# A change to a kernel

A Trainium2 kernel in raw Bass. Each change is traced through the code before it is run; then its result is given, and at the end why.

## The inputs

From the reference program:

~~~python
kernel_name = 'mk_xattn_seq_d2_seqx_r4_96f1b7'
~~~

The reference program's inputs, by name, type and shape:

~~~text
x: float32 [8, 256, 256]
ctx_1024: float32 [8, 256, 256]
L0_xattn_mmha_wq: float32 [256, 256]
L0_xattn_mmha_wq_b: float32 [256]
L0_xattn_mmha_wk: float32 [256, 256]
L0_xattn_mmha_wk_b: float32 [256]
L0_xattn_mmha_wv: float32 [256, 256]
L0_xattn_mmha_wv_b: float32 [256]
L0_xattn_mmha_wo: float32 [256, 256]
L0_xattn_mmha_wo_b: float32 [256]
L0_xattn_mha_wq: float32 [256, 256]
L0_xattn_mha_wq_b: float32 [256]
L0_xattn_mha_wk: float32 [256, 256]
L0_xattn_mha_wk_b: float32 [256]
L0_xattn_mha_wv: float32 [256, 256]
L0_xattn_mha_wv_b: float32 [256]
L0_xattn_mha_wo: float32 [256, 256]
L0_xattn_mha_wo_b: float32 [256]
L0_xattn_ln1_g: float32 [256]
L0_xattn_ln1_b: float32 [256]
L0_xattn_ln2_g: float32 [256]
L0_xattn_ln2_b: float32 [256]
L0_xattn_ln3_g: float32 [256]
L0_xattn_ln3_b: float32 [256]
L0_xattn_ffn_w1: float32 [256, 1024]
L0_xattn_ffn_b1: float32 [1024]
L0_xattn_ffn_w2: float32 [1024, 256]
L0_xattn_ffn_b2: float32 [256]
L1_xattn_sa_wq: float32 [256, 256]
L1_xattn_sa_bq: float32 [256]
L1_xattn_sa_wk: float32 [256, 256]
L1_xattn_sa_bk: float32 [256]
L1_xattn_sa_wv: float32 [256, 256]
L1_xattn_sa_bv: float32 [256]
L1_xattn_sa_wo: float32 [256, 256]
L1_xattn_sa_bo: float32 [256]
L1_xattn_ca_wq: float32 [256, 256]
L1_xattn_ca_bq: float32 [256]
L1_xattn_ca_wk: float32 [256, 256]
L1_xattn_ca_bk: float32 [256]
L1_xattn_ca_wv: float32 [256, 256]
L1_xattn_ca_bv: float32 [256]
L1_xattn_ca_wo: float32 [256, 256]
L1_xattn_ca_bo: float32 [256]
L1_xattn_ln1_g: float32 [256]
L1_xattn_ln1_b: float32 [256]
L1_xattn_ln2_g: float32 [256]
L1_xattn_ln2_b: float32 [256]
L1_xattn_ln3_g: float32 [256]
L1_xattn_ln3_b: float32 [256]
L1_xattn_router_w: float32 [256, 8]
L1_xattn_router_b: float32 [8]
L1_xattn_e_w1: float32 [8, 256, 1024]
L1_xattn_e_b1: float32 [8, 1024]
L1_xattn_e_w2: float32 [8, 1024, 256]
L1_xattn_e_b2: float32 [8, 256]
~~~

## The kernel

This version passes the check below. Parts that the changes do not touch are left out, as marked.

~~~python
from contextlib import ExitStack
import numpy as np
import concourse.bass as bass
from concourse import mybir
F32 = mybir.dt.float32
F32R = mybir.dt.float32r
BF16 = mybir.dt.bfloat16
U32 = mybir.dt.uint32
I32 = mybir.dt.int32
ALU = mybir.AluOpType
ACT = mybir.ActivationFunctionType
AX_X = mybir.AxisListType.X
P = 128
B, S, D = 8, 256, 256
H, DK = 16, 16
FF, E = 1024, 8
TILES = S // P
KC = D // P
FC = FF // P
HPC = H // KC
LANES = 4
TURNS = B // LANES
CALLS = 4
NCALL = CALLS * LANES
ALL_TILES = B * TILES
# ... lines 26 to 28 left out
GROUP = 256
GT = GROUP // P
TOP = 2
REGION = 2 * B * S
EXPERT_TILES = REGION // GROUP
SLOT_TILES = (TOP * B * S + E * (GROUP - 1)) // GROUP
assert SLOT_TILES % 2 == 1
PAIRS = SLOT_TILES // 2
PLACES = SLOT_TILES + 2
# ... lines 38 to 40 left out
LAG = {"scalar": {"ctx": 1, "T": 0.5, "q": 1, "k": 1, "v": 1, "out_T": 0.5, "up": 0.7, "head": 0.3, "shift": 0.5, "final_T": 0.5},
       "vector": {"max": 0.5, "q": 1.7, "k": 1.7, "wo": 1.2, "down": 2, "turn": 0.5, "out": 0.6, "ln": 1.3, "apply": 3, "router": 0.5},
       "gpsimd": {"T": 1, "ln": 1.4},
       "sync": {"ctx": 2, "q": 2, "k": 2, "shift": 1, "store": 1}}
MAX_PACE = 0.75
CAUSAL = (True, False, True, False)
def plan_slot(s):
    steps = []
    if 0 <= s - 3 < NCALL:
        c, lane = divmod(s - 3, LANES)
        steps += [(0.9, "weigh", lane, (c, 3)), (1.3, "out", lane, (c, 1)), (2.5, "turn", lane, c), (3.5, "out_T", lane, c), (5, "wo", lane, c)]
        if c == 1:
            steps += [(5.5, "ln", lane, FFN), (5.5, "apply", lane, FFN), (9.2, "T", lane, FFN)]
            steps += [(10.2 + j, "up", lane, j) for j in range(FC // 2)]
# ... lines 55 to 73 left out
    if 0 <= s - 1 < NCALL:
        c, lane = divmod(s - 1, LANES)
        steps += [(MAX_PACE * h, "max", lane, (c, h)) for h in range(H)]
        steps += [(MAX_PACE * H + 1.4, "shift", lane, c)]
# ... lines 78 to 93 left out
USES = {"ctx": 1, "T": 1, "q": 1, "k": 1, "v": 1, "shift": 1, "turn": 2, "out_T": 1, "wo": 1, "up": 1, "down": 1, "final_T": 1, "router": 1, "rank": 1}
# ... lines 95 to 102 left out
def build(nc, t, out):
    with ExitStack() as ctx:
        def sb(name, shape, dt=F32):
            return ctx.enter_context(nc.sbuf_tensor(name, shape, dt))
        x_rows = nc.dram_tensor("x_rows", [B, S, D], F32).ap()
        slots_x = nc.dram_tensor("slots_x", [X_TILES * GROUP, D], F32).ap()
# ... lines 109 to 117 left out
def attention_part(nc, t, x_rows, slots_x, zeros, ident, minus_half, eps, top, slot_of, next_slot):
    with ExitStack() as ctx:
        def sb(name, shape, dt=F32):
            return ctx.enter_context(nc.sbuf_tensor(name, shape, dt))
        def ring(n, name, shape, dt=F32):
# ... lines 123 to 125 left out
        def sem(name):
            return ctx.enter_context(nc.semaphore(name))
        wq = [sb(f"wq{c}", [P, KC, D]) for c in range(CALLS)]
        wk = [sb(f"wk{c}", [P, KC, D]) for c in range(CALLS)]
        wv = [sb(f"wv{c}", [P, KC, D]) for c in range(CALLS)]
        wo = [sb(f"wo{c}", [P, KC, D]) for c in range(CALLS)]
        w1 = sb("w1", [P, KC, FF])
        w2 = sb("w2", [P, FC, D])
        bq = sb("bq", [P, CALLS, KC])
        bk = sb("bk", [P, CALLS, KC])
        b1 = sb("b1", [P, FC])
        bv = sb("bv", [P, CALLS, KC])
        bo = sb("bo", [P, CALLS, D])
        b2 = sb("b2", [P, D])
# ... lines 140 to 143 left out
        gain = {k: sb(f"gain_{k}", [P, D]) for k in post}
        shift = {k: sb(f"shift_{k}", [P, D]) for k in post}
# ... lines 146 to 148 left out
        x = ring(LANES, "x", [P, TILES, D])
# ... lines 150 to 153 left out
        ctx_in = ring(2, "ctx_in", [P, TILES, D])
        h = ring(2, "h", [P, TILES, D])
# ... lines 156 to 161 left out
        before = sb("before", [P, P], BF16)
# ... lines 163 to 177 left out
        o = sb("o", [P, TILES, D])
        oT = sb("oT", [P, KC, S])
        hidden = sb("hidden", [P, FC, S])
# ... lines 181 to 184 left out
        centred = sb("centred", [P, TILES, D])
# ... lines 186 to 199 left out
        work_full = sem("work_full")
# ... lines 201 to 232 left out
        stored = sem("stored")
        def nth(it, kind, lane, arg):
# ... lines 235 to 263 left out
        def _(sp):
            def rows_of(src, it, lane):
                return src.rearrange("b (t p) d -> p (b t) d", p=P)[:, bass.ds((it * LANES + lane) * TILES, TILES), :]
# ... lines 267 to 278 left out
            for w, name in ((w1, "L0_xattn_ffn_w1"), (w2, "L0_xattn_ffn_w2")):
                sp.dma_start(w[:], t[name].rearrange("(k p) n -> p k n", p=P)).then_inc(loaded_ffn, 16)
            sp.wait_ge(consts, 1)
            sp.dma_start(slots_x[E * REGION:E * REGION + GROUP, :].rearrange("(g p) d -> p g d", p=P), zeros[:].unsqueeze(1).to_broadcast([P, GT, D])).then_inc(zeroed, 16)
            def stack_q(it, lane, c):
                buf = (c * LANES + lane) % 3
                sp.wait_ge(q_hi_ready, nth(it, "q", lane, c))
                for half in range(KC):
                    for row in (0, 2 * DK):
                        at = half * 64 + row
                        sp.dma_start(q_stack[buf][at:at + DK].bitcast(F32), q_hi[:, half, :].bitcast(F32)).then_inc(stacked[buf], 16)
                rows = q_stack[buf][3 * DK:3 * DK + 65:64].bitcast(F32)
                sp.dma_start(rows, zeros[0:2].unsqueeze(1).to_broadcast([2, HPC, S])).then_inc(stacked[buf], 16)
                sp.wait_ge(q_lo_ready, nth(it, "q", lane, c))
                for half in range(KC):
                    at = half * 64 + DK
                    sp.dma_start(q_stack[buf][at:at + DK].bitcast(F32), q_lo[:, half, :].bitcast(F32)).then_inc(stacked[buf], 16)
            def stack_k(it, lane, c):
                buf = (c * LANES + lane) % 3
                sp.wait_ge(k_hi_ready, nth(it, "k", lane, c))
                for half in range(KC):
                    for row in (0, DK):
                        at = half * 64 + row
                        sp.dma_start(k_stack[buf][at:at + DK].bitcast(F32), k_hi[:, half, :].bitcast(F32)).then_inc(stacked[buf], 16)
                sp.wait_ge(k_lo_ready, nth(it, "k", lane, c))
                for half in range(KC):
                    at = half * 64 + 2 * DK
                    sp.dma_start(k_stack[buf][at:at + DK].bitcast(F32), k_lo[:, half, :].bitcast(F32)).then_inc(stacked[buf], 16)
            def stack_shift(it, lane, c):
                sp.wait_ge(shift_T_ready, nth(it, "shift", lane, c))
                buf = (c * LANES + lane) % 3
                rows = q_stack[buf][3 * DK:3 * DK + 65:64].bitcast(F32)
                sp.dma_start(rows, neg_max_T[:].bitcast(F32)).then_inc(shift_stacked[buf], 16)
            def next_context(it, lane, _):
                sp.wait_ge(ctx_T_ready, nth(it, "ctx", lane, 0))
                if lane < 2:
                    load_context(it, lane + 2)
                else:
                    load_context((it + 1) % TURNS, lane - 2)
            def store(it, lane, _):
                sp.wait_ge(work_full, filled(it, "final_T", lane, FINAL))
                sp.dma_start(rows_of(x_rows, it, lane), x[lane][:]).then_inc(stored, 16)
            def load(it, lane, when):
                if when == "late":
                    sp.wait_ge(x_free[lane - 2], it + FREE_AT_FIRST)
                    load_x(it, lane)
                else:
                    sp.wait_ge(scattered[lane], SCATTER * (it + 1))
                    load_x((it + 1) % TURNS, lane)
            with sp.Fori(0, TURNS) as it:
                run(it, {"ctx": next_context, "q": stack_q, "k": stack_k, "shift": stack_shift, "store": store, "load": load}, LAG["sync"])
            sp.wait_ge(zeroed, 16)
            for lane in (0, 1):
                sp.wait_ge(x_in[lane], 16 * (TURNS + 1))
            for lane in range(LANES):
                sp.wait_ge(scattered[lane], SCATTER * TURNS)
            for i in range(2):
                sp.wait_ge(ctx_loaded[i], 16 * (2 * TURNS + 1))
        @block.gpsimd
        def _(pool):
            pool.memset(ident[:], 0.0)
            pool.memset(minus_half[:], -0.5)
            pool.memset(eps[:], EPS)
            pool.memset(mask_qk[:], 0.0)
            pool.memset(mask_kq[:], 0.0)
            pool.memset(ident_b[:], 0.0)
            pool.memset(zeros[:], 0.0)
            pool.memset(ones[:], 1.0)
            pool.iota(iota_e[:], pattern=[[1, E]], base=0, channel_multiplier=0, allow_small_or_imprecise_dtypes=True)
            pool.iota(next_slot[:], pattern=[[REGION, E]], base=0, channel_multiplier=0, allow_small_or_imprecise_dtypes=True)
            for buf in v:
                pool.memset(buf[:], 1.0)
            pool.memset(k_stack[2][:].bitcast(F32), 1.0)
            pool.memset(q_stack[2][:].bitcast(F32), 0.0)
            pool.drain()
            for m in (ident, ident_b):
                pool.affine_select(out=m[:], in_=m[:], compare_op=ALU.not_equal, fill=1.0, base=0, pattern=[[-1, P]], channel_multiplier=1)
            pool.affine_select(out=before[:], in_=ones[:], compare_op=ALU.is_gt, fill=0.0, base=0, pattern=[[1, P]], channel_multiplier=-1)
            pool.affine_select(out=mask_qk[:], in_=mask_qk[:], compare_op=ALU.is_ge, fill=MASKED, base=0, pattern=[[-1, P]], channel_multiplier=1)
            pool.affine_select(out=mask_kq[:], in_=mask_kq[:], compare_op=ALU.is_ge, fill=MASKED, base=0, pattern=[[1, P]], channel_multiplier=-1)
            pool.drain()
            pool.sem_inc(consts, 1)
            def inverse_root(it, lane, stage):
                pool.wait_ge(var_ready, nth(it, "ln", lane, stage))
                pool.tensor_tensor(var_eps[:], mean_var[:, :, 1], eps[:], ALU.add)
                pool.drain()
                pool.tensor_tensor(rstd[:], var_eps[:], minus_half[:], ALU.pow).then_inc(rstd_ready, 1)
            pool.wait_ge(loaded_rows, 16 * FIRST_ROWS)
            def add_bias(it, lane, stage):
                if stage == 1 and lane == 0:
                    pool.wait_ge(loaded_rest, 16 * REST_ROWS)
                pool.wait_ge(work_full, filled(it, "T", lane, stage))
                row = b2[:] if stage == FFN else bo[:, stage, :]
                pool.tensor_tensor(x[lane][:], x[lane][:], row.unsqueeze(1).to_broadcast([P, TILES, D]), ALU.add).then_inc(x_biased, 1)
            def scatter(it, lane, stage):
                pool.wait_ge(slots_ready, nth(it, "rank", lane, stage))
                pool.sem_inc(gate, 1)
                for i in range(TILES):
                    for j in range(TOP):
                        pool.indirect_dma_start(slots_x, bass.IndirectOffsetOnAxis(ap=slots[lane][:, j, i:i + 1], axis=0), x[lane][:, i, :], None).then_inc(scattered[lane], 16)
            def free_x(it, lane, _):
                pool.wait_ge(scattered[lane], SCATTER * (it + 1))
# ... lines 381 to 384 left out
        def _(pe):
# ... lines 386 to 400 left out
            def rows_T(it, lane, stage):
# ... lines 402 to 404 left out
                else:
                    pe.wait_ge(h_ready, nth(it, "ln", lane, stage))
# ... lines 407 to 414 left out
            def project_q(it, lane, c):
                pe.wait_ge(reordered, c + 1)
                pe.wait_ge(hT_ready, nth(it, "T", lane, c))
                project(it, "q", lane, c, wq, hT[lane % 2])
            def project_k(it, lane, c):
                if not CAUSAL[c]:
                    pe.wait_ge(ctx_T_ready, nth(it, "ctx", lane, 0))
                project(it, "k", lane, c, wk, hT[lane % 2] if CAUSAL[c] else cT[lane])
            def project_rows(it, kind, lane, arg, w, src, chunks):
                dst = take(it, kind, lane, arg)
                for i in range(TILES):
                    for k in range(chunks):
                        last = pe.matmul(dst[:, i * D:(i + 1) * D], src[:, k, i * P:(i + 1) * P], w[:, k, :], start=(k == 0), stop=(k == chunks - 1))
# ... lines 428 to 445 left out
            def shift_T(it, lane, c):
# ... lines 447 to 449 left out
                dst = take(it, "shift", lane, c)
# ... lines 451 to 468 left out
            def weigh_values(it, lane, arg):
# ... lines 470 to 472 left out
                if g == 0:
                    pe.wait_ge(v_ready, nth(it, "v", lane, c))
# ... lines 475 to 493 left out
            def out_T(it, lane, c):
                pe.wait_ge(o_ready, nth(it, "turn", lane, c))
                transpose_rows(take(it, "out_T", lane, c), o).then_inc(work_full, 1)
            def out_project(it, lane, c):
                pe.wait_ge(oT_ready, nth(it, "out_T", lane, c))
                project_rows(it, "wo", lane, c, wo[c], oT, KC)
            def final_T(it, lane, stage):
                pe.wait_ge(h_ready, nth(it, "ln", lane, stage))
                transpose_rows(take(it, "final_T", lane, stage), x[lane]).then_inc(work_full, 1)
            def router(it, lane, stage):
                pe.wait_ge(final_T_ready, nth(it, "final_T", lane, stage))
# ... lines 505 to 509 left out
            def rank(it, lane, stage):
                pe.wait_ge(both_ready, nth(it, "router", lane, stage))
# ... lines 512 to 514 left out
            def up(it, lane, j):
                if j == 0:
                    pe.wait_ge(loaded_ffn, 16 * 2)
                    pe.wait_ge(hT_ready, nth(it, "T", lane, FFN))
# ... lines 519 to 524 left out
            def down(it, lane, _):
                pe.wait_ge(hidden_ready, nth(it, "up", lane, FC // 2 - 1))
                project_rows(it, "down", lane, FFN, w2, hidden, FC)
            with pe.Fori(0, TURNS) as it:
                run(it, {"ctx": ctx_T, "T": rows_T, "q": project_q, "k": project_k, "v": project_v, "max": scores_for_max,
                             "shift": shift_T, "head": scores, "weigh": weigh_values, "turn": turn, "out_T": out_T, "wo": out_project, "up": up, "down": down,
                         "final_T": final_T, "router": router, "rank": rank}, {})
        @block.scalar
        def _(act):
            def load_biases(c, done):
# ... lines 535 to 540 left out
                act.dma_start(bo[:, c, :], t[biases[c].format("o")].partition_broadcast(P)).then_inc(done, 16)
# ... lines 542 to 551 left out
            for k, name in post.items():
                act.dma_start(gain[k][:], t[name + "_g"].partition_broadcast(P)).then_inc(loaded_rest, 16)
                act.dma_start(shift[k][:], t[name + "_b"].partition_broadcast(P)).then_inc(loaded_rest, 16)
            with nc.allow_non_contiguous_dma(reason="1024 biases"):
                act.dma_start(b1[:], t["L0_xattn_ffn_b1"].rearrange("(f p) -> p f", p=P)).then_inc(loaded_rest, 16)
            act.dma_start(b2[:], t["L0_xattn_ffn_b2"].partition_broadcast(P)).then_inc(loaded_rest, 16)
            act.dma_start(router_w[:], t["L1_xattn_router_w"].rearrange("(k p) n -> p k n", p=P)).then_inc(loaded_rest, 16)
            act.dma_start(router_b[:], t["L1_xattn_router_b"].partition_broadcast(P)).then_inc(loaded_rest, 16)
# ... lines 560 to 590 left out
            def shift_T(it, lane, c):
                act.wait_ge(work_full, filled(it, "shift", lane, c))
                act.activation(neg_max_T[:], bank("shift", lane, c)[0:H, 0:S], ACT.Copy).then_inc(shift_T_ready, 1)
                act.drain()
                act.sem_inc(freed("shift", lane, c), 1)
# ... lines 596 to 607 left out
            def up(it, lane, j):
                act.wait_ge(work_full, filled(it, "up", lane, j))
                for m in range(2):
                    f = 2 * j + m
                    act.activation(hidden[:, f, :], bank("up", lane, j)[:, m * S:(m + 1) * S], ACT.Relu, bias=b1[:, f:f + 1])
                act.drain()
                act.sem_inc(freed("up", lane, j), 1)
# ... lines 615 to 623 left out
            with act.Fori(0, TURNS) as it:
                run(it, {"ctx": ctx_T, "v": values, "T": rows_T, "q": hi_part("q", q_hi, bq, q_hi_ready), "k": hi_part("k", k_hi, bk, k_hi_ready),
                              "shift": shift_T, "head": exps, "out_T": out_T, "up": up, "final_T": final_T}, LAG["scalar"])
        @block.vector
        def _(dve):
# ... lines 629 to 654 left out
            def apply_norm(it, lane, stage):
                src = x[lane]
                if stage in post:
                    for i in range(TILES):
                        dve.scalar_tensor_tensor(out=centred[:, i, :], in0=src[:, i, :], scalar=mean_var[:, i, 0:1], in1=gain[stage][:], op0=ALU.subtract, op1=ALU.mult)
                    dve.drain()
                dve.wait_ge(rstd_ready, nth(it, "ln", lane, stage))
                for i in range(TILES):
                    if stage in post:
                        last = dve.scalar_tensor_tensor(out=src[:, i, :], in0=centred[:, i, :], scalar=rstd[:, i:i + 1], in1=shift[stage][:], op0=ALU.mult, op1=ALU.add)
                    else:
                        last = dve.tensor_scalar(h[lane % 2][:, i, :], src[:, i, :], mean_var[:, i, 0:1], rstd[:, i:i + 1], ALU.subtract, ALU.mult)
                last.then_inc(h_ready, 1)
                dve.drain()
            def lo_part(kind, hi, dst, bias, hi_ready, ready):
                def step(it, lane, c):
                    if c == 1 and lane == 0:
                        dve.wait_ge(loaded_rest, 16 * REST_ROWS)
                    dve.wait_ge(hi_ready, nth(it, kind, lane, c))
                    for half in range(KC):
                        dve.scalar_tensor_tensor(out=dst[:, half, :], in0=bank(kind, lane, c)[:, half * S:(half + 1) * S], scalar=bias[:, c, half:half + 1],
                                                 in1=hi[:, half, :].bitcast(F32), op0=ALU.add, op1=ALU.subtract)
# ... lines 677 to 706 left out
            def residual(it, kind, lane, arg, stage):
                dve.wait_ge(work_full, filled(it, kind, lane, arg))
                dve.wait_ge(x_biased, nth(it, "T", lane, stage))
# ... lines 710 to 712 left out
            def choose(it, lane, stage):
# ... lines 714 to 722 left out
                dve.tensor_copy(top[:, bass.ds((it * LANES + lane) * TILES, TILES), :], ordered[:])
# ... lines 724 to 731 left out
            def give_slots(it, lane, stage):
# ... lines 733 to 747 left out
                dve.tensor_copy(slot_of[:, :, bass.ds((it * LANES + lane) * TILES, TILES)], slot_f[:])
            with dve.Fori(0, TURNS) as it:
                run(it, {"ln": norm, "apply": apply_norm, "q": lo_part("q", q_hi, q_lo, bq, q_hi_ready, q_lo_ready), "k": lo_part("k", k_hi, k_lo, bk, k_hi_ready, k_lo_ready),
                              "max": row_max, "out": copy_out, "turn": normalise,
                              "wo": lambda it, lane, c: residual(it, "wo", lane, c, c),
                              "down": lambda it, lane, _: residual(it, "down", lane, FFN, FFN),
                          "router": choose, "rank": give_slots}, LAG["vector"])
def count_residuals():
    place, n = {}, 0
    for _, kind, lane, arg in STEPS:
        if kind in ("wo", "down"):
            place[kind, lane, arg] = n
            n += 1
    return place
X_PLACE = count_residuals()
def moe_part(nc, t, out, x_rows, slots_x, zeros, ident, minus_half, top, slot_of, next_slot):
    with ExitStack() as ctx:
        def sb(name, shape, dt=F32):
            return ctx.enter_context(nc.sbuf_tensor(name, shape, dt))
        def two(name, shape, dt=F32):
            return [sb(f"{name}{i}", shape, dt) for i in range(2)]
        def sem(name):
            return ctx.enter_context(nc.semaphore(name))
        x_all = sb("x_all", [P, ALL_TILES, D])
        b1 = sb("e_b1", [P, E, FC])
        gain = sb("ln3_gain", [P, D])
        shift = sb("ln3_shift", [P, D])
        iota_e = sb("iota_e", [P, E])
        iota_s = sb("iota_s", [P, PLACES])
        counts = sb("counts", [P, E])
        free_slot = sb("free_slot", [P, E], I32)
        tiles_i = sb("tiles_i", [P, E], I32)
        tiles_f = sb("tiles_f", [P, E])
        ends = [sb(f"ends{i}", [P, E]) for i in range(2)]
        past = sb("past", [P, PLACES, E])
        tiles_past = sb("tiles_past", [P, PLACES, E])
        passed = sb("passed", [P, PLACES])
        start = sb("start", [P, PLACES])
        source_f = sb("source_f", [P, PLACES])
        tile_expert = sb("tile_expert", [P, PLACES], I32)
        tile_source = sb("tile_source", [P, PLACES], I32)
        picks = TOP * ALL_TILES
        gap = sb("gap", [P, ALL_TILES, E])
        total = sb("total", [P, ALL_TILES])
        ratio = sb("ratio", [P, ALL_TILES])
        share = sb("share", [P, ALL_TILES, TOP])
        picked_f = sb("picked_f", [P, picks])
        expert_i = sb("expert_i", [P, picks], U32)
        expert_f = sb("expert_f", [P, picks])
        moved = sb("moved", [P, E])
# ... lines 798 to 804 stand in the diff
        b2_e = two("e_b2_", [P, D])
        rows = two("rows", [P, GT, D])
        rows_hi, rows_lo = two("rows_hi", [P, KC, GROUP], F32R), two("rows_lo", [P, KC, GROUP], F32R)
        hidden = sb("e_hidden", [P, FC, GROUP])
        hidden_hi, hidden_lo = two("e_hidden_hi", [P, FC, GROUP], F32R), two("e_hidden_lo", [P, FC, GROUP], F32R)
        result = two("result", [P, GT, D])
        GOT = 4
        got = [sb(f"got{i}", [P, TOP, TILES, D]) for i in range(GOT)]
        stats = sb("e_stats", [P, TILES, 6])
        mean_var = sb("e_mean_var", [P, TILES, 2])
        var_eps = sb("e_var_eps", [P, TILES])
        rstd = sb("e_rstd", [P, TILES])
        centred = sb("centred_e", [P, TILES, D])
        y = two("e_y", [P, TILES, D])
        bank = [ctx.enter_context(nc.psum_tensor(f"moe{i}", [P, 512], F32)) for i in range(8)]
        up_bank, down_bank, turn_bank = bank[0:4], bank[4:6], bank[6:8]
        slots_y = nc.dram_tensor("slots_y", [SLOT_TILES * GROUP, D], F32).ap()
        x_tiles = slots_x.rearrange("(s g p) d -> p (s g) d", p=P, g=GT)
        y_tiles = slots_y.rearrange("(s g p) d -> p (s g) d", p=P, g=GT)
        gate = sem("gate")
        small = sem("small_loaded")
        x_loaded = sem("x_loaded")
        made = sem("made")
        counted = sem("counted")
        tails_zeroed = sem("tails_zeroed")
        gaps, exps = sem("gaps"), sem("exps")
# ... lines 831 to 837 stand in the diff
        w1_lo_ready = sem("w1_lo_ready")
        w2_hi_ready = sem("w2_hi_ready")
        w2_lo_ready = sem("w2_lo_ready")
        rows_T_full = sem("rows_T_full")
        rows_hi_ready = sem("rows_hi_ready")
        rows_lo_ready = sem("rows_lo_ready")
        up_full = sem("up_full")
        hidden_ready = sem("e_hidden_ready")
        hidden_hi_ready = sem("hidden_hi_ready")
        hidden_lo_ready = sem("hidden_lo_ready")
        b1_ready = sem("e_b1_ready")
        down_full = sem("down_full")
        result_ready = sem("result_ready")
        written = [sem(f"written{i}") for i in range(2)]
        gathered = [sem(f"gathered{b}") for b in range(B)]
        summed = sem("summed")
        var_ready, rstd_ready = sem("e_var_ready"), sem("e_rstd_ready")
        y_ready = sem("y_ready")
        y_out = [sem(f"y_out{i}") for i in range(2)]
        SMALL_LOADS = 3
        QUARTERS = FC // 2
        last_tile = SLOT_TILES - 1
        block = ctx.enter_context(nc.Block())
        @block.sync
        def _(sp):
            with nc.allow_non_contiguous_dma(reason="biases"):
                sp.dma_start(b1[:], t["L1_xattn_e_b1"].rearrange("e (f p) -> p e f", p=P)).then_inc(small, 16)
            w1_rows = t["L1_xattn_e_w1"].rearrange("e (k p) n -> p (e k) n", p=P)
            w2_rows = t["L1_xattn_e_w2"].rearrange("e (k p) n -> p (e k) n", p=P)
            def expert(s):
                return sp.value_load(tile_expert[0:1, bass.ds(s, 1)], min_val=0, max_val=E - 1)
            def source(s):
# ... lines 870 to 877 stand in the diff
                sp.dma_start(rows[i][:], x_tiles[:, bass.ds(at * GT, GT), :]).then_inc(rows_loaded[i], 16)
            def write(s, i):
                sp.wait_ge(result_ready, s + 1)
                sp.dma_start(y_tiles[:, bass.ds(s * GT, GT), :], result[i][:]).then_inc(written[i], 16)
# ... lines 882 to 896 stand in the diff
            sp.dma_start(shift[:], t["L1_xattn_ln3_b"].partition_broadcast(P)).then_inc(small, 16)
            def step(n, i, e, at):
                sp.wait_ge(rows_T_full, n + 1)
# ... lines 900 to 905 stand in the diff
                for i in (1, 0):
# ... lines 907 to 920 stand in the diff
                sp.wait_ge(rows_loaded[i], 16 * (PAIRS + 2 - i))
            out_rows = out.rearrange("b (t p) d -> p (b t) d", p=P)
            for b in range(B):
                sp.wait_ge(y_ready, b + 1)
                sp.dma_start(out_rows[:, b * TILES:(b + 1) * TILES, :], y[b % 2][:]).then_inc(y_out[b % 2], 16)
            for i in range(2):
                sp.wait_ge(y_out[i], 16 * (B // 2))
        @block.gpsimd
        def _(pool):
            pool.iota(iota_e[:], pattern=[[1, E]], base=0, channel_multiplier=0, allow_small_or_imprecise_dtypes=True)
# ... lines 931 to 947 stand in the diff
            def inverse_root(b):
                pool.wait_ge(var_ready, b + 1)
                pool.tensor_tensor(rstd[:], var_eps[:], minus_half[:], ALU.pow).then_inc(rstd_ready, 1)
            for b in range(B):
                if b >= GOT:
                    pool.wait_ge(summed, b - GOT + 1)
                for m in range(TILES):
                    for j in range(TOP):
                        at = j * ALL_TILES + b * TILES + m
                        pool.indirect_dma_start(got[b % GOT][:, j, m, :], None, slots_y, bass.IndirectOffsetOnAxis(ap=result_slot[:, at:at + 1], axis=0)).then_inc(gathered[b], 16)
                if b >= 1:
                    inverse_root(b - 1)
            inverse_root(B - 1)
        @block.tensor
        def _(pe):
            def turn(n, i, nth):
                pe.wait_ge(rows_loaded[i], 16 * nth)
                for k in range(KC):
                    for m in range(GT):
                        last = pe.transpose(turn_bank[i][:, k * GROUP + m * P:k * GROUP + (m + 1) * P], rows[i][:, m, k * P:(k + 1) * P], ident[:])
                last.then_inc(rows_T_full, 1)
            def pair_products(dst, lhs, rhs, first, end):
                for m, (a, b) in enumerate(((0, 0), (1, 0), (0, 1))):
                    last = pe.matmul(dst, lhs[a], rhs[b], start=first and m == 0, stop=end and m == 2)
                return last
            def up(n, i):
                pe.wait_ge(rows_lo_ready, n + 1)
                for q in range(QUARTERS):
                    pe.wait_ge(w1_lo_ready, n * QUARTERS + q + 1)
                    if not isinstance(n, int):
                        pe.wait_ge(hidden_ready, (n - 1) * QUARTERS + q + 1)
                    for m in range(2):
                        f = 2 * q + m
                        for k in range(KC):
                            last = pair_products(up_bank[q][:, m * GROUP:(m + 1) * GROUP], [w[i][:, k, f * P:(f + 1) * P] for w in (w1_hi, w1_lo)],
                                                 [r[i][:, k, :] for r in (rows_hi, rows_lo)], k == 0, k == KC - 1)
                    last.then_inc(up_full, 1)
            def down(n, i):
                for m in range(GT):
                    for f in range(FC):
                        if m == 0 and f % 2 == 0:
                            pe.wait_ge(w2_lo_ready, n * QUARTERS + f // 2 + 1)
                            pe.wait_ge(hidden_lo_ready, n * QUARTERS + f // 2 + 1)
                        last = pair_products(down_bank[i][:, m * D:(m + 1) * D], [h[i][:, f, m * P:(m + 1) * P] for h in (hidden_hi, hidden_lo)],
                                             [w[i][:, f, :] for w in (w2_hi, w2_lo)], f == 0, f == FC - 1)
                last.then_inc(down_full, 1)
            turn(0, 0, 1)
            up(0, 0)
            turn(1, 1, 1)
            with pe.Fori(0, PAIRS) as j:
# ... lines 998 to 1004 left out
        def _(act):
            def first_high(i, nth, q):
                if q == 0:
                    act.wait_ge(w1_loaded[i], 16 * nth)
# ... lines 1009 to 1013 left out
            def step(n, i, nth):
                act.wait_ge(b1_ready, n + 1)
                for q in range(QUARTERS):
                    first_high(1 - i, nth, q)
                    if not isinstance(n, int):
                        act.wait_ge(hidden_lo_ready, (n - 1) * QUARTERS + q + 1)
                    act.wait_ge(up_full, n * QUARTERS + q + 1)
# ... lines 1021 to 1028 left out
            for e in range(E):
                at = act.value_load(free_slot[0:1, e:e + 1], min_val=0, max_val=E * REGION - GROUP)
                act.dma_start(slots_x[bass.ds(at, GROUP), :].rearrange("(g p) d -> p g d", p=P), zeros[:].unsqueeze(1).to_broadcast([P, GT, D])).then_inc(tails_zeroed, 16)
            act.wait_ge(gaps, 1)
            act.activation(gap[:].rearrange("p t e -> p (t e)"), gap[:].rearrange("p t e -> p (t e)"), ACT.Exp).then_inc(exps, 1)
            for q in range(QUARTERS):
                first_high(0, 1, q)
            act.wait_ge(gaps, 2)
            act.activation(ratio[:], ratio[:], ACT.Exp).then_inc(exps, 1)
            rows_high(0, 0)
            step(0, 0, 1)
            with act.Fori(0, PAIRS) as j:
                for i in (1, 0):
                    step(j * 2 + 2 - i, i, j + 2)
        @block.vector
        def _(dve):
            def then(_):
                dve.drain()
            wide = [P, ALL_TILES, E]
            then(dve.tensor_copy(free_slot[:], next_slot[:]))
            dve.sem_inc(counted, 1)
            dve.tensor_tensor(gap[:], top[:], top[:, :, 0:1].to_broadcast(wide), ALU.subtract).then_inc(gaps, 1)
            dve.wait_ge(made, 1)
            then(dve.scalar_tensor_tensor(out=counts[:], in0=iota_e[:], scalar=-float(REGION), in1=next_slot[:], op0=ALU.mult, op1=ALU.add))
            then(dve.tensor_scalar(tiles_i[:], counts[:], float(GROUP - 1), None, ALU.add))
            then(dve.tensor_scalar(tiles_i[:], tiles_i[:], GROUP.bit_length() - 1, None, ALU.logical_shift_right))
            dve.tensor_copy(tiles_f[:], tiles_i[:])
            then(dve.tensor_copy(ends[0][:], tiles_i[:]))
            at = 0
            for step in (1, 2, 4):
                dve.tensor_copy(ends[1 - at][:, 0:step], ends[at][:, 0:step])
                then(dve.tensor_tensor(ends[1 - at][:, step:], ends[at][:, step:], ends[at][:, :-step], ALU.add))
                at = 1 - at
            end = ends[at]
            then(dve.tensor_tensor(past[:], end[:].unsqueeze(1).to_broadcast([P, PLACES, E]), iota_s[:].unsqueeze(2).to_broadcast([P, PLACES, E]), ALU.is_le))
            dve.tensor_tensor(tiles_past[:], past[:], tiles_f[:].unsqueeze(1).to_broadcast([P, PLACES, E]), ALU.mult)
            then(dve.tensor_reduce(passed[:], past[:], AX_X, ALU.add))
            dve.tensor_reduce(start[:], tiles_past[:], AX_X, ALU.add)
            dve.tensor_scalar(tile_expert[:], passed[:], float(E - 1), None, ALU.min)
            then(dve.scalar_tensor_tensor(out=source_f[:], in0=passed[:], scalar=float(EXPERT_TILES), in1=iota_s[:], op0=ALU.mult, op1=ALU.add))
            then(dve.tensor_tensor(source_f[:], source_f[:], start[:], ALU.subtract))
            then(dve.tensor_scalar(tile_source[:], source_f[:], float(E * EXPERT_TILES), None, ALU.min))
            dve.sem_inc(tiles_known, 1)
            def fetch_bias(s, i):
                e = dve.value_load(tile_expert[0:1, bass.ds(s, 1)], min_val=0, max_val=E - 1)
                dve.tensor_copy(b1_e[i][:].unsqueeze(1), b1[:, bass.ds(e, 1), :]).then_inc(b1_ready, 1)
            def first_low(s, i, q):
                dve.wait_ge(w1_hi_ready, s * QUARTERS + q + 1)
                cols = slice(q * 2 * P, (q + 1) * 2 * P)
# ... lines 1078 to 1084 stand in the diff
            def hidden_low(n, i, q):
                dve.wait_ge(hidden_hi_ready, n * QUARTERS + q + 1)
                dve.tensor_tensor(hidden_lo[i][:, 2 * q:2 * q + 2, :], hidden[:, 2 * q:2 * q + 2, :], hidden_hi[i][:, 2 * q:2 * q + 2, :].bitcast(F32), ALU.subtract).then_inc(hidden_lo_ready, 1)
            def add_bias(n, i, nth):
                dve.wait_ge(b2_loaded[i], 16 * nth)
                dve.wait_ge(written[i], 16 * nth)
                dve.wait_ge(down_full, n + 1)
                dve.tensor_tensor(result[i][:], down_bank[i][:].rearrange("p (g d) -> p g d", g=GT), b2_e[i][:].unsqueeze(1).to_broadcast([P, GT, D]), ALU.add).then_inc(result_ready, 1)
            def shares():
                dve.wait_ge(exps, 1)
                then(dve.tensor_reduce(total[:], gap[:], AX_X, ALU.add))
                then(dve.reciprocal(total[:], total[:]))
                then(dve.tensor_tensor(gap[:, :, 0:TOP], gap[:, :, 0:TOP], total[:].unsqueeze(2).to_broadcast([P, ALL_TILES, TOP]), ALU.mult))
                dve.tensor_tensor(ratio[:], gap[:, :, 1], gap[:, :, 0], ALU.subtract).then_inc(gaps, 1)
                dve.wait_ge(exps, 2)
                then(dve.tensor_scalar(total[:], ratio[:], 1.0, None, ALU.add))
                then(dve.reciprocal(share[:, :, 0], total[:]))
                then(dve.tensor_tensor(share[:, :, 1], ratio[:], share[:, :, 0], ALU.mult))
            def result_places():
                dve.tensor_copy(picked_f[:], slot_of[:].rearrange("p j t -> p (j t)"))
                then(dve.tensor_scalar(expert_i[:], slot_of[:].rearrange("p j t -> p (j t)"), REGION.bit_length() - 1, None, ALU.logical_shift_right))
                dve.tensor_copy(expert_f[:], expert_i[:])
                then(dve.tensor_tensor(moved[:], end[:], tiles_f[:], ALU.subtract))
                then(dve.scalar_tensor_tensor(out=moved[:], in0=iota_e[:], scalar=-float(EXPERT_TILES), in1=moved[:], op0=ALU.mult, op1=ALU.add))
                shape = [P, picks, E]
                then(dve.tensor_tensor(is_expert[:], expert_f[:].unsqueeze(2).to_broadcast(shape), iota_e[:].unsqueeze(1).to_broadcast(shape), ALU.is_equal))
                then(dve.tensor_tensor(is_expert[:], is_expert[:], moved[:].unsqueeze(1).to_broadcast(shape), ALU.mult))
                then(dve.tensor_reduce(expert_f[:], is_expert[:], AX_X, ALU.add))
                then(dve.scalar_tensor_tensor(out=result_slot[:], in0=expert_f[:], scalar=float(GROUP), in1=picked_f[:], op0=ALU.mult, op1=ALU.add))
                dve.sem_inc(results_known, 1)
            def step(n, i):
                fetch_bias(n + 1, 1 - i)
                for q in range(QUARTERS):
                    first_low(n + 1, 1 - i, q)
                    hidden_low(n, i, q)
                rows_low(n + 1, 1 - i)
                for q in range(QUARTERS):
                    second_low(n, i, q)
            for i in range(2):
                dve.sem_inc(written[i], WRITTEN_AT_FIRST)
            dve.wait_ge(small, 16)
            fetch_bias(0, 0)
            for q in range(QUARTERS):
                first_low(0, 0, q)
            shares()
            rows_low(0, 0)
            step(0, 0)
            result_places()
            with dve.Fori(0, PAIRS) as j:
                for i in (1, 0):
                    n = j * 2 + 2 - i
                    step(n, i)
                    add_bias(n - 1, 1 - i, j + 1)
            add_bias(last_tile, 0, PAIRS + 1)
            dve.wait_ge(small, 16 * SMALL_LOADS)
            dve.wait_ge(x_loaded, 16)
            for b in range(B):
                rows_b = range(b * TILES, (b + 1) * TILES)
                dve.wait_ge(gathered[b], 16 * TOP * TILES)
                for j in range(TOP):
                    for m in rows_b:
                        last = dve.scalar_tensor_tensor(out=x_all[:, m, :], in0=got[b % GOT][:, j, m - b * TILES, :], scalar=share[:, m, j:j + 1], in1=x_all[:, m, :], op0=ALU.mult, op1=ALU.add)
                    if j == TOP - 1:
                        last.then_inc(summed, 1)
                    then(last)
                for m in rows_b:
                    last = dve.bn_stats(stats[:, m - b * TILES, :], x_all[:, m, :])
                then(last)
                for m in range(TILES):
                    last = dve.bn_aggr(mean_var[:, m, :], stats[:, m, :])
                then(last)
                dve.tensor_scalar(var_eps[:], mean_var[:, :, 1], EPS, None, ALU.add).then_inc(var_ready, 1)
                for m in rows_b:
                    last = dve.scalar_tensor_tensor(out=centred[:, m - b * TILES, :], in0=x_all[:, m, :], scalar=mean_var[:, m - b * TILES, 0:1], in1=gain[:], op0=ALU.subtract, op1=ALU.mult)
                then(last)
                dve.wait_ge(rstd_ready, b + 1)
                if b >= 2:
                    dve.wait_ge(y_out[b % 2], 16 * (b // 2))
                for m in range(TILES):
                    last = dve.scalar_tensor_tensor(out=y[b % 2][:, m, :], in0=centred[:, m, :], scalar=rstd[:, m:m + 1], in1=shift[:], op0=ALU.mult, op1=ALU.add)
                last.then_inc(y_ready, 1)
                then(last)
_OUT = ((B, S, D), "float32")
def kernel(**inputs):
    from concourse import bacc
    from concourse.bass_utils import run_bass_kernel_spmd
    nc = bacc.Bacc("TRN2", target_bir_lowering=False, num_devices=1)
    arrays, tensors = {}, {}
    for name, value in inputs.items():
        a = np.ascontiguousarray(value)
        arrays[f"in_{name}"] = a
        tensors[name] = nc.dram_tensor(f"in_{name}", a.shape, mybir.dt.from_np(a.dtype), kind="ExternalInput").ap()
    out = nc.dram_tensor("out_0", _OUT[0], F32, kind="ExternalOutput").ap()
    build(nc, tensors, out)
    r = run_bass_kernel_spmd(nc, [arrays], core_ids=[0])
    return r.results[0]["out_0"]
~~~

## The check

Each version is built for the chip and then run in the instruction-level simulator with its race detector on. The run must end, and the outputs must be finite and agree with the reference within bounds. A version can fail by a data race, a semaphore race, a deadlock, NaN or inf, wrong values, a read of memory that it has not written, or a refusal by the build. The simulator fills memory that was never written with NaN and refuses most reads of bytes that still belong to an earlier tile.

## Change 1, to the kernel above

~~~diff
--- before.py
+++ after.py
@@ -798,7 +798,7 @@
         is_expert = sb("is_expert", [P, picks, E])
         result_slot = sb("result_slot", [P, picks], U32)
         w1 = two("e_w1", [P, KC, FF])
-        w2 = sb("e_w2", [P, FC, D])
+        w2 = two("e_w2", [P, FC, D])
         w1_hi, w1_lo = two("e_w1_hi", [P, KC, FF], F32R), two("e_w1_lo", [P, KC, FF], F32R)
         w2_hi, w2_lo = two("e_w2_hi", [P, FC, D], F32R), two("e_w2_lo", [P, FC, D], F32R)
         b1_e = two("e_b1_", [P, FC])
@@ -831,7 +831,7 @@
         tiles_known = sem("tiles_known")
         results_known = sem("results_known")
         w1_loaded = [sem(f"w1_loaded{i}") for i in range(2)]
-        w2_loaded = sem("w2_loaded")
+        w2_loaded = [sem(f"w2_loaded{i}") for i in range(2)]
         b2_loaded = [sem(f"b2_loaded{i}") for i in range(2)]
         rows_loaded = [sem(f"rows_loaded{i}") for i in range(2)]
         w1_hi_ready = sem("w1_hi_ready")
@@ -870,8 +870,8 @@
                 return sp.value_load(tile_source[0:1, bass.ds(s, 1)], min_val=0, max_val=E * EXPERT_TILES)
             def fetch_first(e, i):
                 sp.dma_start(w1[i][:], w1_rows[:, bass.ds(e * KC, KC), :]).then_inc(w1_loaded[i], 16)
-            def fetch_second(e):
-                sp.dma_start(w2[:], w2_rows[:, bass.ds(e * FC, FC), :]).then_inc(w2_loaded, 16)
+            def fetch_second(e, i):
+                sp.dma_start(w2[i][:], w2_rows[:, bass.ds(e * FC, FC), :]).then_inc(w2_loaded[i], 16)
             def fetch_bias(e, i):
                 sp.dma_start(b2_e[i][:].unsqueeze(1), t["L1_xattn_e_b2"][bass.ds(e, 1), :].partition_broadcast(P)).then_inc(b2_loaded[i], 16)
             def fetch_rows(at, i):
@@ -882,15 +882,14 @@
             sp.wait_ge(tiles_known, 1)
             e0, e1 = expert(0), expert(1)
             fetch_first(e0, 0)
-            fetch_second(e0)
+            fetch_second(e0, 0)
             fetch_bias(e0, 0)
             at0, at1 = source(0), source(1)
             sp.wait_ge(tails_zeroed, 16 * E)
             fetch_rows(at0, 0)
             fetch_rows(at1, 1)
             fetch_first(e1, 1)
-            sp.wait_ge(w2_lo_ready, QUARTERS)
-            fetch_second(e1)
+            fetch_second(e1, 1)
             fetch_bias(e1, 1)
             sp.dma_start(x_all[:], x_rows.rearrange("b (t p) d -> p (b t) d", p=P)).then_inc(x_loaded, 16)
             sp.dma_start(gain[:], t["L1_xattn_ln3_g"].partition_broadcast(P)).then_inc(small, 16)
@@ -900,6 +899,8 @@
                 fetch_rows(at, i)
                 sp.wait_ge(w1_lo_ready, (n + 1) * QUARTERS)
                 fetch_first(e, i)
+                sp.wait_ge(w2_lo_ready, (n + 1) * QUARTERS)
+                fetch_second(e, i)
             e2, at2 = expert(2), source(2)
             step(0, 0, e2, at2)
             with sp.Fori(0, PAIRS) as j:
@@ -907,14 +908,13 @@
                     n = j * 2 + 2 - i
                     e, next_e, at = expert(n + 2), expert(n + 1), source(n + 2)
                     step(n, i, e, at)
-                    sp.wait_ge(w2_lo_ready, (n + 1) * QUARTERS)
-                    fetch_second(next_e)
                     write(n - 1, 1 - i)
                     fetch_bias(next_e, 1 - i)
             write(last_tile, 0)
             for i in range(2):
                 sp.wait_ge(w1_loaded[i], 16 * (PAIRS + 2 - i))
-            sp.wait_ge(w2_loaded, 16 * (SLOT_TILES + 1))
+            for i in range(2):
+                sp.wait_ge(w2_loaded[i], 16 * (PAIRS + 2 - i))
             sp.wait_ge(b2_loaded[0], 16 * (PAIRS + 1))
             sp.wait_ge(b2_loaded[1], 16 * (PAIRS + 1))
             for i in range(2):
@@ -931,17 +931,17 @@
             pool.iota(iota_s[:], pattern=[[1, PLACES]], base=0, channel_multiplier=0, allow_small_or_imprecise_dtypes=True)
             pool.drain()
             pool.sem_inc(made, 1)
-            def second_high(s, i):
-                pool.wait_ge(w2_loaded, 16 * (s + 1))
+            def second_high(i, nth):
+                pool.wait_ge(w2_loaded[i], 16 * nth)
                 pool.sem_inc(gate, 1)
                 for q in range(QUARTERS):
-                    pool.tensor_copy(w2_hi[i][:, 2 * q:2 * q + 2, :], w2[:, 2 * q:2 * q + 2, :]).then_inc(w2_hi_ready, 1)
-            second_high(0, 0)
+                    pool.tensor_copy(w2_hi[i][:, 2 * q:2 * q + 2, :], w2[i][:, 2 * q:2 * q + 2, :]).then_inc(w2_hi_ready, 1)
+            second_high(0, 1)
             with pool.Fori(0, PAIRS) as j:
                 for i in (1, 0):
                     n = j * 2 + 2 - i
                     pool.wait_ge(up_full, n * QUARTERS + 1)
-                    second_high(n, i)
+                    second_high(i, j + 2 - i)
             for i in range(2):
                 pool.wait_ge(written[i], 16 * (PAIRS + 1 - i) + WRITTEN_AT_FIRST)
             pool.wait_ge(results_known, 1)
@@ -1078,7 +1078,7 @@
                 dve.tensor_tensor(w1_lo[i][:, :, cols], w1[i][:, :, cols], w1_hi[i][:, :, cols].bitcast(F32), ALU.subtract).then_inc(w1_lo_ready, 1)
             def second_low(s, i, q):
                 dve.wait_ge(w2_hi_ready, s * QUARTERS + q + 1)
-                dve.tensor_tensor(w2_lo[i][:, 2 * q:2 * q + 2, :], w2[:, 2 * q:2 * q + 2, :], w2_hi[i][:, 2 * q:2 * q + 2, :].bitcast(F32), ALU.subtract).then_inc(w2_lo_ready, 1)
+                dve.tensor_tensor(w2_lo[i][:, 2 * q:2 * q + 2, :], w2[i][:, 2 * q:2 * q + 2, :], w2_hi[i][:, 2 * q:2 * q + 2, :].bitcast(F32), ALU.subtract).then_inc(w2_lo_ready, 1)
             def rows_low(n, i):
                 dve.wait_ge(rows_hi_ready, n + 1)
                 dve.tensor_tensor(rows_lo[i][:].rearrange("p k g -> p (k g)"), turn_bank[i][:], rows_hi[i][:].bitcast(F32).rearrange("p k g -> p (k g)"), ALU.subtract).then_inc(rows_lo_ready, 1)
~~~

### Trace

**Step 1, the hunks.**
- 798: `w2` goes from one [P, FC, D] tensor to two.
- 831: `w2_loaded` becomes two semaphores.
- 870: `fetch_second(e, i)` targets `w2[i]` and `w2_loaded[i]`.
- 882: both first calls take an index, and `sp.wait_ge(w2_lo_ready, QUARTERS)` goes away ahead of the tile 1 `fetch_second`, `fetch_bias(e1, 1)`, the `x_all` load and the `gain` and `shift` loads (the last two increment `small`).
- 900: `step` gains a `w2_lo_ready` wait and `fetch_second(e, i)`.
- 907: the loop loses its own such wait and fetch; the final waits are split per buffer.
- 931: `second_high(i, nth)` reads `w2[i]`, waiting `16 * nth`.
- 1078: `second_low` reads `w2[i]`.

**Step 2, space.** FC = 8 and D = 256, so one `w2` is 8192 bytes per partition. With PLACES = 25, ALL_TILES = 16 and picks = 32, the tensors up to `result_slot` take 23448. `w1` adds 16384, `w2` 16384, `w1_hi/lo` 32768, `w2_hi/lo` 32768, `b1_e` 64, `b2_e` 2048, `rows` 4096, `rows_hi/lo` 8192, `hidden` 8192, `hidden_hi/lo` 32768, `result` 4096, `got` 16384, statistics 80, `centred` 2048, `y` 4096. The sum is 203816. The outer tensors are declared in left-out lines; their uses suggest about 2.2 KB. About 206040 results, against roughly 208 KiB = 212992 usable. Near 6.8 KiB remains, so this fits.

**Step 3, load counts.** SLOT_TILES = 6136 // 256 = 23 and PAIRS = 11. `w2[0]` gets tile 0, tile 2 from `step(0, 0, ...)`, and 11 loads in the loop: 13 = PAIRS + 2. `w2[1]` gets tile 1 and 11 more: 12 = PAIRS + 1. Both equal the final waits `16 * (PAIRS + 2 - i)`. On Pool, `second_high(0, 1)` takes load 1 of buffer 0. At j = 0, i = 1 gives n = 1, nth = 1; i = 0 gives n = 2, nth = 2. At j = 5: n = 11, nth = 6, and n = 12, nth = 7. At j = 10: n = 21, nth = 11, and n = 22, nth = 12. The k-th load of each buffer is always the one waited for.

**Step 4, overwriting `w2[i]`.** Can the load of tile n+2 land while tile n is still read? The load waits `w2_lo_ready >= (n + 1) * QUARTERS`. That count needs all four `second_low(n, i, q)`, each behind `w2_hi_ready`, which Pool raises on completing its copy of the same quarter. Both readers have finished. Pool had also waited for the previous load of that buffer, so two loads never share a `w2_loaded[i]` in flight, and every wait on it has a single meaning.

**Step 5, `w2_hi[i]` written earlier.** Pool no longer depends on `w2_lo_ready` of tile n-1 through the fetch. It still waits `up_full >= n * QUARTERS + 1` before the copy. Whether `down(n-2)` precedes `up(n)` on the tensor queue is in the left-out loop body. The tile n-1 work uses the other buffer, so the lost dependency guards nothing in `w2_hi[i]`. `second_low(n-2)` is behind `down(n-2)`, which waits for `w2_lo_ready`.

**Step 6, deadlock.** Does `sp` now wait for something only a later `sp` instruction supplies? `step(0, 0, e2, at2)` waits for `w2_lo_ready >= 4`. That comes from the vector `step(0, 0)`, which needs `w1[1]`, `rows[1]` and `w2[0]`, all issued before. For n = 1, `w2_lo_ready >= 8` needs `w2[1]` (issued in the prologue), `w1[0]` and `rows[0]` of tile 2 (issued in `step(0, ...)`), and up(1). `write(0, 0)` comes after the vector's `step(1, 1)` and `add_bias(0, 0, 1)`, and the wait stood before `write` in the old order too. `next_e` is still used by `fetch_bias`. No cycle appears.

**Step 7, the removed prologue wait.** What else did `sp.wait_ge(w2_lo_ready, QUARTERS)` order? `fetch_bias(e1, 1)` fills a fresh `b2_e[1]`, and `x_all` fills a fresh buffer, so neither has a reader to overtake. The two loads after them increment `small`, already incremented by the `b1` load at the top of the block. The vector engine has two waits on it: `dve.wait_ge(small, 16)` before `fetch_bias(0, 0)`, and `dve.wait_ge(small, 16 * SMALL_LOADS)` near the end. The second takes the total of three loads. The first means "b1 has landed" only if no other load can have incremented `small` before b1's increment is complete.

**Step 8, was that so before?** Four `w2_lo_ready` increments come from `second_low(0, 0, q)` inside the vector's `step(0, 0)`, after `dve.wait_ge(small, 16)` in its program. So `sp` issued the gain load only once that wait had passed.

**Step 9, is there another path now?** Before the gain load, `sp` waits for `tiles_known` and `tails_zeroed`. `dve.sem_inc(tiles_known, 1)` stands before `dve.wait_ge(small, 16)`. `tails_zeroed` comes from scalar-queue DMAs writing zeros at `free_slot` addresses; those addresses are ready at `counted`, again before that wait. The exact scalar wait is left out, but those loads precede its `gaps` and `exps` work. `fetch_rows`, `fetch_first`, `fetch_second` and `fetch_bias` hold no wait. `sp` itself never waits on `small`. Nothing therefore orders the increments of the gain and shift loads after the vector's wait for 16, nor after b1's completion.

**Step 10, consequence.** The Trainium skill's DMA page states that a DMA's engines each post their own share, and that two DMAs in flight on one semaphore can meet a threshold before the first has landed; being on one queue does not order completion. A 16 on `small` can consist partly of gain increments while some of `b1` is missing, and `fetch_bias(0, 0)` would copy it. In actual timing `b1` starts much earlier and the values most likely come out right, but the ambiguity is there for a race detector: different increments can meet one wait.

**Step 11, weighing.** Space, load counts, buffer reuse and progress all close. The surviving fault is the unordered use of `small`, exposed by removing a wait that seemed to guard only `w2`. It should be met first as a semaphore race; a data race on `b1` is its secondary face, and wrong values are unlikely.

Verdict before the run: it fails with a semaphore race (chance of passing: 10 in 100).

### Result

The version failed with a data race.

~~~text
RaceCondition: Single-core race (core 0)
READ(x_rows) without proper synchronization with prior op WRITE(x_rows) that updates stored to 128, but this READ only waited on stored >= 112. Both are SDMA packets (numbered per (queue, engine) ring, over the whole run, in the order their producers registered them): prior is packets on HWDGE queue of SP (qSPDynamicHW) engines 0,1,2,3,4,5,6,7,8,9,10,11,12,13,14,15 (#494 on engine 0); current is packets on HWDGE queue of SP (qSPDynamicHW) engines 0,1,2,3,4,5,6,7,8,9,10,11,12,13,14,15 (#504 on engine 0): same ring (engine 0), but no packet from #494 up to (not including) #504 carries DMB, and a [cut]
Prior Instruction I-508 :  SP DMACopy wait:S[work_full]>=R[SP_tmp_505] out=[dt.float32@x_rows_set:R[SP_tmp_127][[256, 128], [32768, 2], [1, 256]], R64[SP_bcreg1_lo:SP_bcreg1_hi]] in=[dt.float32@x3_set:[[512, 128], [256, 2], [1, 256]], R64[SP_bcreg1_lo:SP_bcreg1_hi]] queue=qSPDynamicHW mode=Copy oob_is_err=True cce_op=AluOpType.bypass single_packet=False ant_dge_precooked=True  update:S[stored]+=16
Current Instruction I-10581 :  SP DMACopy out=[dt.float32@x_all_set:[[4096, 128], [256, 16], [1, 256]]] in=[dt.float32@x_rows_set:[[256, 128], [32768, 16], [1, 256]]] queue=qSPDynamicHW mode=Copy oob_is_err=True cce_op=AluOpType.bypass single_packet=False ant_dge_precooked=True  update:S[x_loaded]+=16
~~~

## Trying a fix

The `x_all` load (I-10581) reads `x_rows`, whose last store (I-508) brings `stored` to 128, eight stores of 16; the order known reaches only 112. The message is cut after DMB. Change 1 deleted the prologue's `sp.wait_ge(w2_lo_ready, QUARTERS)`. That wait implied tile 0's `w2` load, issued behind the stores on SP; its strongly ordered increments imply their writes had landed. Step 7 weighed only the destination of `x_all`. One ring does not order a read after an earlier write. A repair can wait for `stored` at 128; the end of the attention loop names that requirement directly and leaves the early `w2` fetch alone. The same deletion leaves the `gain` and `shift` increments of `small` unordered against `wait_ge(small, 16)`, as steps 7 to 10 hold; SP can wait for b1 first.

~~~diff
--- before.py
+++ after.py
@@ -328,4 +328,5 @@
             with sp.Fori(0, TURNS) as it:
                 run(it, {"ctx": next_context, "q": stack_q, "k": stack_k, "shift": stack_shift, "store": store, "load": load}, LAG["sync"])
+            sp.wait_ge(stored, 16 * B)
             sp.wait_ge(zeroed, 16)
             for lane in (0, 1):
@@ -893,4 +894,5 @@
             fetch_bias(e1, 1)
             sp.dma_start(x_all[:], x_rows.rearrange("b (t p) d -> p (b t) d", p=P)).then_inc(x_loaded, 16)
+            sp.wait_ge(small, 16)
             sp.dma_start(gain[:], t["L1_xattn_ln3_g"].partition_broadcast(P)).then_inc(small, 16)
             sp.dma_start(shift[:], t["L1_xattn_ln3_b"].partition_broadcast(P)).then_inc(small, 16)
~~~

All eight stores precede the new wait, so 128 is reachable and covers every row that `x_all` reads. The b1 load precedes the wait on `small`, so the later increments follow the ones counted and neither wait can block on a later SP instruction. No space is added. The remaining risk is another order that the deleted wait supplied, most likely in the left-out tensor loop around `w2_hi`; the printed counts close. Chance of passing: 87 in 100.

The patched version passed the check.

The run confirms that the two waits together pass the check (not run on a chip). The wait on `stored` cures the reported race; the wait on `small`, for a hazard that no run reported, was not tested alone. The change is kept. Given up is overlap: every SP load of the expert part now comes after the last store has landed, and `gain`, `shift` and the SP fetches behind them wait for `b1`.

## Why change 1 failed

By the Trainium skill's DMA page, sharing a queue or engine does not order a read behind an earlier write; the full completion count does. Before the change a later load's strongly ordered increments stood in for it.

A chip has the same hole and could read stale rows, though much work separates the two, so the window is likely rarely met (not run).

The trace in hindsight. Step 7 went wrong. It closed the load with "`x_all` fills a fresh buffer, so neither has a reader to overtake", which tests only the destination. The source, `x_rows`, is DRAM written by `store`, and the printed SP waits after the attention loop omit `stored`. Step 9 then listed what precedes the gain load without asking the same about `x_rows`. Step 11 and the verdict inherited the gap: they took `small` for the only surviving fault. Step 5 also states one order backwards: `down(n-2)` waits for `w2_lo_ready`, so it comes after `second_low(n-2)`, not before it.

The `small` ambiguity of steps 7 to 10 follows from the DMA page and the printed code, apart from the scalar wait that step 9 names as left out, but no run reported it. The read of `x_rows` is issued before the gain and shift loads, which fits its being reported first. In the patched version SP issues those two loads only after `small` has reached 16, which `b1` alone supplies. The space total of 203816, 23 slot tiles and the load counts 13 and 12 recount correctly.

To carry over. When a wait is removed ahead of DMA loads, check each load's source as well as its destination: for a source that earlier DMAs wrote, find the wait still ahead of the load that shows those writes have landed, either by their own full count or by a count that implies it.
